# A change to a kernel

A Trainium2 kernel in raw Bass. Each change is traced through the code before it is run; then its result is given, and at the end why.

## The inputs

From the reference program:

~~~python
kernel_name = 'mk_flamingo_gated_d1_seqx_r8_055a3b'
~~~

The reference program's inputs, by name, type and shape:

~~~text
x: float32 [4, 256, 256]
ctx_2048: float32 [4, 256, 256]
g_xattn: float32 [1]
g_ffn: float32 [1]
L0_xattn_ln_w: float32 [256]
L0_xattn_ln_b: float32 [256]
L0_xattn_wq: float32 [2048, 256]
L0_xattn_wq_scale: float32 []
L0_xattn_q_in_scale: float32 [256]
L0_xattn_wqx: float32 [2048, 256]
L0_xattn_wqx_scale: float32 []
L0_xattn_qx_in_scale: float32 [256]
L0_xattn_wk: float32 [1024, 256]
L0_xattn_wk_scale: float32 []
L0_xattn_k_in_scale: float32 [256]
L0_xattn_wv: float32 [1024, 256]
L0_xattn_wv_scale: float32 []
L0_xattn_v_in_scale: float32 [256]
L0_xattn_w_kv_x: float32 [2048, 256]
L0_xattn_qln_w: float32 [128]
L0_xattn_qln_b: float32 [128]
L0_xattn_kln_w: float32 [128]
L0_xattn_kln_b: float32 [128]
L0_xattn_qxln_w: float32 [128]
L0_xattn_qxln_b: float32 [128]
L0_xattn_kxln_w: float32 [128]
L0_xattn_kxln_b: float32 [128]
L0_xattn_wproj: float32 [256, 4096]
L0_xattn_proj_w_scale: float32 []
L0_xattn_proj_in_scale: float32 []
L0_xattn_proj_smooth: float32 [4096]
L0_ffn_w_gate: float32 [256, 8]
L0_ffn_w1: float32 [8, 256, 512]
L0_ffn_w3: float32 [8, 256, 512]
L0_ffn_w2: float32 [8, 512, 256]
~~~

## The kernel

This version passes the check below. Parts that the changes do not touch are left out, as marked.

~~~python
from collections import namedtuple
from contextlib import ExitStack
import concourse.bass as bass
from concourse import mybir
P = 128
F32, F32R = mybir.dt.float32, mybir.dt.float32r
BF16, F16, I16 = mybir.dt.bfloat16, mybir.dt.float16, mybir.dt.int16
ALU = mybir.AluOpType
ACT = mybir.ActivationFunctionType
AX = mybir.AxisListType.X
EPS = 1e-5
FP8_MAX = 448.0
# ... lines 13 to 24 left out
def attention(nc, x, ctxT, wT, wkvT, wpT, cols, eye, w_gate, tables, firsts, acc, attn_gate, ident, col, half, spare, row_norm,
              route, x_hat, out, expert_w, early, w1, w3, w2):
    B, S, H = x.shape
# ... lines 28 to 37 left out
    with es:
        def sb(name, shape, dt=F32):
            return es.enter_context(nc.sbuf_tensor(name, shape, dt))
        def sem(name):
            return es.enter_context(nc.semaphore(name))
# ... lines 43 to 57 left out
        in_scale = sb("in_scale", [P, 8])
        in_shift = sb("in_shift", [P, 8])
# ... lines 60 to 73 left out
        shared = sb("shared", [P, 2 * 2 * S + 3 * HC])
        qk = shared[:, 2 * 2 * S:]
        ctx_raw = shared[:, 0:KT * T].rearrange("p (k t) -> p k t", k=KT)
        qk_hi = sb("qk_hi", [P, 4 * HC], F32R)
        qk_lo = sb("qk_lo", [P, 4 * HC], F32R)
        k_next = sb("k_next", [P, B, ST, D])
        v_hi = sb("v_hi", [P, B, ST, 3 * D], F32R)
        v_lo = sb("v_lo", [P, B, ST, 3 * D], F32R)
        nmax = sb("nmax", [P, 2, 2])
        psumm = sb("psumm", [P, 2, 2])
        rsum = sb("rsum", [P, 2, 2])
        probs = shared[:, 0:2 * 2 * S].rearrange("p (s t) -> p s t", s=2)
        pt_hi = sb("pt_hi", [P, ST * 2, S], F32R)
        pt_lo = sb("pt_lo", [P, ST * 2, S], F32R)
        y_bf = sb("y_bf", [P, 2, 2 * S], BF16)
        late_home = [k_next[:, 2].rearrange("p s d -> p (s d)"), k_next[:, 3].rearrange("p s d -> p (s d)"),
                     start[:, QN - 2 * D:QN], route.table[:, 0:2 * D]]
        in_home = start[:, QN - NC_C * D:QN - NC_C * D + 2 * S].bitcast(BF16).rearrange("p (a c) -> p a c", a=2)
        cq = sb("cq", [P, 2, 2, 2 * S], F32R)
        other_junk = [y_bf[:, i, :].rearrange("p (n d) -> p n d", d=D) for i in range(2)]
        no_row = y_bf[:, 0, :].bitcast(F32)
        v0_raw = shared[:, KT * T:KT * T + KT * D].rearrange("p (k d) -> p k d", k=KT)
        v0_w = cq[:, 1, 0, :].rearrange("p (n k d) -> p n k d", n=2, k=KT)
        gate = sb("gate", [P, 4])
        early_at, early_pick, early_row, early_slot = early_tiles(early, NT, route.gate_w.shape[2])
        pj_a, pj_b = bank("pj_a"), bank("pj_b")
        s_bank = [bank("s_0"), bank("s_1")]
        t_bank = [bank("t_0"), route.bank]
        o_bank, acc_bank = bank("o_bank"), bank("acc_bank")
        cols_loaded = sem("cols_loaded")
        x_loaded = [sem(f"x_loaded_{c}") for c in range(3)]
        ctx_loaded = [sem(f"ctx_loaded_{c}") for c in range(3)]
        w_loaded, wp_loaded = sem("w_loaded"), sem("wp_loaded")
        consts_ready, ln_stats, ln_chain, ln_rstd = sem("consts_ready"), sem("ln_stats"), sem("ln_chain"), sem("ln_rstd")
        z_ready, zt_done = sem("z_ready"), sem("zt_done")
        xq_y, xq_clip, xq_grid, xq_ready = sem("xq_y"), sem("xq_clip"), sem("xq_grid"), sem("xq_ready")
        first_centred, own_q_centred, first_q_ready, first_widened, next_widened = (
            sem("first_centred"), sem("own_q_centred"), sem("first_q_ready"), sem("first_widened"), sem("next_widened"))
        ln_shift_part, ln_shift = sem("ln_shift_part"), sem("ln_shift")
        ctx_hi_done, ctx_split = sem("ctx_hi_done"), sem("ctx_split")
        w_summed, w_centred = sem("w_summed"), sem("w_centred")
        w_hi_done, w_ready = sem("w_hi_done"), sem("w_ready")
        wp_hi_done, wp_ready = sem("wp_hi_done"), sem("wp_ready")
        pj_done, stats_ready, var_eps, rstd_ready, normq_done, normkv_done = (
            sem("pj_done"), sem("stats_ready"), sem("var_eps"), sem("rstd_ready"),
            sem("normq_done"), sem("normkv_done"))
        tq_done, aff_done, qhi_done, khi_done, ksplit_done, qsplit_done, xsplit_done = (
            sem("tq_done"), sem("aff_done"), sem("qhi_done"), sem("khi_done"), sem("ksplit_done"),
            sem("qsplit_done"), sem("xsplit_done"))
        scores_done, max_done, exp_done, rsum_ready, probs_ready = (
            sem("scores_done"), sem("max_done"), sem("exp_done"), sem("rsum_ready"), sem("probs_ready"))
        pt_done, pthi_done, ptlo_done = sem("pt_done"), sem("pthi_done"), sem("ptlo_done")
        pv_done, o_read, clip_done, grid_done, cq_done = (
            sem("pv_done"), sem("o_read"), sem("clip_done"), sem("grid_done"), sem("cq_done"))
        tile_out, counted = sem("tile_out"), sem("counted")
        place_chain, early_placed, tops_found = sem("place_chain"), sem("early_placed"), sem("tops_found")
        out_done, acc_read = sem("out_done"), sem("acc_read")
        gated, x_reloaded, x1_ready = sem("gated"), sem("x_reloaded"), sem("x1_ready")
        x1_stats, x1_mean, x1_eps, x1_rstd_ready = sem("x1_stats"), sem("x1_mean"), sem("x1_eps"), sem("x1_rstd_ready")
        xnt_turned, xnt_ready, logits_done, capped = sem("xnt_turned"), sem("xnt_ready"), sem("logits_done"), sem("capped")
        choice_chain, chosen_ready = sem("choice_chain"), sem("chosen_ready")
        act_gate, w_meaned, w_scales_ready = sem("act_gate"), sem("w_meaned"), sem("w_scales_ready")
        ones_set, inverted = sem("ones_set"), sem("inverted")
        v0_loaded, v0_scaled, v0_high, v0_ready = sem("v0_loaded"), sem("v0_scaled"), sem("v0_high"), sem("v0_ready")
        v0_done, v0_copied, v0_split = sem("v0_done"), sem("v0_copied"), sem("v0_split")
        pool_gate, var_eps0 = sem("pool_gate"), sem("var_eps0")
        U = B * G
        CENTRED = (NC_C + 1, NC_C - 1)
        FIRST_PARTS = (2, 0, 3, 1)
        SCALES = ((0, 1, 2, 3, 4, 4, 5, None), (0, 1, 2, 3, 5, None, 7, 7))
        pt_bank, hd_bank = t_bank
        E = route.gate_w.shape[2]
        T_LANE, T_PLACE, T_BEFORE = firsts[0], firsts[4], firsts[-1]
        xnT = [start[:, b * KT * S:(b + 1) * KT * S].rearrange("p (k t) -> p k t", k=KT) for b in range(B)]
        HATS = [range(2 * b, 2 * b + 2) for b in range(B - 1)] + [range(NT - 2, NT - 1), range(NT - 1, NT)]
        RANKED = (range(0, NT - 2 * ST), range(NT - 2 * ST, NT - ST), range(NT - ST, NT))
# ... lines 150 to 152 left out
        def input_tile(n):
            c = min(n // 8, 2)
            i, w = n - 8 * c, (chunks[c][1] - chunks[c][0]) * P
            typ, k = (i // KT, i % KT) if c < 2 else (i % 4, i // 4)
            if c < 2:
                return c, typ * KT + k, t_bank[c][:, k * w:(k + 1) * w], homes[c].bitcast(BF16)[:, i * w:(i + 1) * w]
            return c, typ * KT + k, t_bank[k][:], late_home[i - 4].bitcast(BF16) if i >= 4 else (y_bf, in_home)[i % 2][:, i // 2, :]
# ... lines 160 to 172 left out
        def later_blocks(g):
            return (4, 5, 6) if g % 2 == 0 else (4, 6, 7) if g + 1 < G else (4, 6)
# ... lines 175 to 194 left out
        def _(sp):
# ... lines 196 to 198 left out
            def load_w(g):
# ... lines 200 to 206 left out
                for blk, src, at, n in both + own:
                    sp.dma_start(w_raw[:, :, blk * D:(blk + n) * D], src[:, :, at:at + n * D]).then_inc(w_loaded, 16)
# ... lines 209 to 260 left out
        def _(pe):
# ... lines 262 to 322 left out
            def turn_heads(u, b, i, to=hd_bank):
                if i < 2:
                    pe.wait_ge((normq_done, normkv_done)[i], 2 * u + 2)
                if u > 0:
                    pe.wait_ge(aff_done, 3 * u + i)
                for j, blk in enumerate(((0, 1), (4, 5), (2, 3))[i]):
                    for st in range(ST):
                        c = (j * ST + st) * P
                        ahead = blk == 4 and u // B % 2 == 1
                        n = k_next[:, b, st, :] if ahead else qn[:, b % 2, st, blk * D:(blk + 1) * D]
                        m = pe.transpose(to[:, c:c + P], n, ident[:])
                m.then_inc(tq_done, 1)
# ... lines 335 to 367 left out
            def turn_input(c):
                pe.wait_ge(z_ready, c + 1)
                if c == 2:
                    pe.wait_ge(xq_y, 16)
# ... lines 372 to 375 left out
                m.then_inc(zt_done, 1)
            pe.wait_ge(cols_loaded, 32)
            turn_input(0)
            turn_input(1)
            pe.wait_ge(first_widened, 2)
            pe.wait_ge(first_q_ready, 1)
            for n in range(2):
                project_q(0, 0, 0, n, early_banks[n][0], 0)
            pe.wait_ge(first_widened, 3)
            pe.wait_ge(w_ready, 1)
            pe.wait_ge(ctx_split, 1)
            for n in range(2):
                project_kv(0, 0, 0, n, early_banks[n][1], 0)
            pe.wait_ge(next_widened, 2)
            project_q(1, 0, 1, 0, o_bank, 0)
            pe.wait_ge(next_widened, 3)
            pe.wait_ge(ctx_split, 2)
            project_kv(1, 0, 1, 0, acc_bank, 0)
            turn_input(2)
            turn_heads(0, 0, 0, s_bank[0])
            turn_heads(0, 0, 1, s_bank[1])
            turn_heads(0, 0, 2, pj_b)
            project_q(1, 0, 1, 1, pj_a, 1)
            scores(0, 0, 0, 0)
            scores(0, 0, 0, 1)
            pe.wait_ge(aff_done, 3)
            project_kv(1, 0, 1, 1, pj_b, 1)
            pe.wait_ge(xq_y, 20)
            turn_probs(0, 0, 0)
            scores(0, 0, 1, 0)
            scores(0, 0, 1, 1)
            turn_probs(0, 0, 1)
            pe.wait_ge(v0_ready, 1)
            pe.wait_ge(xq_ready, 2)
            pe.wait_ge(normq_done, 3)
            project_v0(o_bank, 0)
            pe.wait_ge(xq_y, 24)
            turn_heads(1, 1, 0)
            pe.wait_ge(next_widened, 11)
# ... lines 415 to 422 stand in the diff
            project_kv(2, 0, 2, 1, pj_b, 4)
            turn_heads(1, 1, 2)
            pe.wait_ge(normq_done, 5)
            values(0, 0, 0)
            def step(g, par, b):
                u = 4 * g + b
                gv, pv, bv = later(g, par, b, 2)
                bh = later(g, par, b, 1)[2]
                g1, p1, b1 = later(g, par, b, -1)
                g2, p2, b2 = later(g, par, b, -2)
                if above(u, 0):
                    turn_probs(u - 1, 1, 0)
                scores(u, b, 0, 0)
                scores(u, b, 0, 1)
                if below(u + 1):
                    turn_heads(u + 1, bh, 0)
                if below(u + 2):
                    if bv == 0:
                        pe.wait_ge(w_ready, gv + 1)
                    project_q(u + 2, pv, bv, 0)
                if above(u, 0):
                    turn_probs(u - 1, 1, 1)
                if below(u + 2):
                    project_kv(u + 2, pv, bv, 0)
                if above(u, 1):
                    out_project(g2, p2, b2, u - 2, 1)
                if below(u + 1):
                    turn_heads(u + 1, bh, 1)
                if above(u, 0):
                    values(u - 1, b1, 1)
                turn_probs(u, 0, 0)
                scores(u, b, 1, 0)
# ... lines 455 to 458 left out
                if below(u + 1):
                    turn_heads(u + 1, bh, 2)
# ... lines 461 to 510 left out
            turn_heads(30, 2, 0)
# ... lines 512 to 517 left out
            turn_heads(30, 2, 1)
# ... lines 519 to 521 left out
            turn_heads(30, 2, 2)
# ... lines 523 to 529 left out
            turn_heads(31, 3, 0)
            scores(30, 2, 0, 1)
            scores(30, 2, 1, 0)
            turn_heads(31, 3, 1)
            values(29, 1, 1)
            turn_probs(30, 0, 0)
            turn_heads(31, 3, 2)
# ... lines 537 to 577 left out
        def _(act):
            def square_q(v, st, src=pj_a, junk=sq_junk[:, 0:4]):
                act.wait_ge(pj_done, 2 * (2 * v + st) + 1 if above(v, 0) else st + 1)
                for j in range(4):
                    act.activation(junk[:, j, :], src[:, j * D:(j + 1) * D], ACT.Square, scale=float(D) ** -0.5,
                                   accum_out=ssq[:, st, j:j + 1])
            def square_kv(v, b, st, src=pj_b, junk=sq_junk[:, 4:]):
                act.wait_ge(pj_done, 2 * (2 * v + st) + 2 if above(v, 0) else st + 3)
                even, _, _, n = pair_of(v)
                for j in range(3 if even else 1):
                    act.activation(junk[:, j, :], src[:, j * D:(j + 1) * D], ACT.Square, scale=float(D) ** -0.5,
# ... lines 589 to 592 left out
                act.copy(v_hi[:, b, st, 0:vs], src[:, first:first + vs]).then_inc(stats_ready, 1)
            def copy_v0(half, src):
                act.wait_ge(v0_done, half + 1)
                act.copy(v_hi[:, 2 * half:2 * half + 2, :, 2 * D:3 * D],
                         src[:].rearrange("p (b s d) -> p b s d", b=2, s=ST)).then_inc(v0_copied, 1)
            def exps(u, a, st):
                f = 4 * u + 2 * a + st
                act.wait_ge(max_done, f + 1)
                if above(f, 1):
                    act.wait_ge(pt_done, f - 1)
                for h in range(2):
                    e = act.activation(probs[:, st, h * S:(h + 1) * S], s_bank[st][:, h * S:(h + 1) * S], ACT.Exp,
                                       bias=nmax[:, st, h:h + 1], accum_out=psumm[:, st, h:h + 1])
                e.then_inc(exp_done, 1)
            def probs_hi(u, a, st):
                act.wait_ge(pt_done, 4 * u + 2 * a + st + 1)
                if u > U - 4:
                    act.wait_ge(pv_done, 2 * u + a)
                act.copy(pt_hi[:, :, st * P:(st + 1) * P],
                         turned(u, a, st)[:].rearrange("p (n s) -> p n s", n=4)).then_inc(pthi_done, 1)
            def affine(u, i, src=hd_bank):
                act.wait_ge(tq_done, 3 * u + i + 1)
                at = (0, 2 * HC, HC)[i]
                for w, c0, n in (((0, 0, HC),), ((2, 0, S), (3, S, S)), ((1, 0, HC),))[i]:
                    m = act.activation(qk[:, at + c0:at + c0 + n], src[:, c0:c0 + n], ACT.Identity,
                                       scale=head_w[:, 2 * w:2 * w + 1], bias=head_w[:, 2 * w + 1:2 * w + 2])
                m.then_inc(aff_done, 1)
# ... lines 620 to 632 left out
            def weights_hi(g, par, c):
                if g == 0:
                    act.wait_ge((own_q_centred, w_centred, first_centred, first_centred)[c], 1 + c // 3)
# ... lines 636 to 645 left out
            def affine_in(n):
                c, col_i, src, to = input_tile(n)
                act.wait_ge(zt_done, c + 1)
# ... lines 649 to 652 left out
                act.activation(to, src, ACT.Identity, scale=in_scale[:, col_i:col_i + 1],
                               bias=in_shift[:, col_i:col_i + 1]).then_inc(xq_y, 1)
# ... lines 655 to 658 left out
            def square(n):
                v, st = n // ST, n % ST
                if n >= 1:
                    act.wait_ge(stats_ready, n)
                if n >= 2:
                    act.wait_ge(rstd_ready, n - 1)
                square_q(v, st, early_banks[n][0])
                square_kv(v, v, st, early_banks[n][1])
            def widen_first(m):
                _, _, y, to = input_part(m)
                act.wait_ge(xq_grid, m + 1)
                act.activation(to, y.rearrange("p (k t) -> p k t", k=to.shape[1]), ACT.Copy, scale=1.0 / GRID).then_inc(first_widened, 1)
# ... lines 671 to 677 left out
                affine_in(n)
            weights_hi(0, 0, 2)
            weights_hi(0, 0, 0)
            for n in range(8, 10):
                affine_in(n)
            widen_first(0)
            widen_first(1)
            weights_hi(0, 0, 3)
            for n in range(10, 12):
                affine_in(n)
            weights_hi(0, 0, 1)
            split_ctx(0)
            widen_first(2)
            square_q(0, 0, early_banks[0][0])
            for n in range(12, 16):
                affine_in(n)
            split_ctx(1)
            square_kv(0, 0, 0, early_banks[0][1])
            square_q(0, 1, early_banks[1][0], other_junk[0])
            square_kv(0, 0, 1, early_banks[1][1], other_junk[1])
            row_scale(2)
            split_ctx(2)
            act.wait_ge(v0_scaled, 1)
            act.copy(v0_w[:, 0], v0_raw).then_inc(v0_high, 1)
            affine(0, 0, s_bank[0])
            act.wait_ge(v0_ready, 1)
            affine(0, 1, s_bank[1])
            act.wait_ge(ctx_split, 3)
            affine(0, 2, pj_b)
            for n in range(16, 20):
                affine_in(n)
            exps(0, 0, 0)
# ... lines 710 to 725 stand in the diff
            affine(1, 1)
            copy_v0(1, s_bank[1])
            weights_hi(1, 1, 2)
            weights_hi(1, 1, 3)
            act.wait_ge(stats_ready, 5)
            square_q(2, 1)
            square_kv(2, 2, 1)
            smooth(0, 0, 0)
            def prepare(g, b, place):
                if 0 < g < G - 1 and b < 2:
                    weights_hi(g + 1, (g + 1) % 2, 2 * b + place)
            def step(g, par, b):
                u = 4 * g + b
                bv = (b + 2) % B
                g1 = later(g, par, b, -1)[0]
                affine(u, 2)
                if above(u, 0):
                    probs_hi(u - 1, 1, 0)
                prepare(g, b, 0)
                exps(u, 0, 0)
                if below(u + 1):
                    affine(u + 1, 0)
                if above(u, 0):
                    probs_hi(u - 1, 1, 1)
                if below(u + 2):
                    square_q(u + 2, 0)
                    square_kv(u + 2, bv, 0)
                prepare(g, b, 1)
                exps(u, 0, 1)
                if above(u, 0):
                    smooth(g1, u - 1, 1)
                probs_hi(u, 0, 0)
                if below(u + 1):
                    affine(u + 1, 1)
                exps(u, 1, 0)
                probs_hi(u, 0, 1)
# ... lines 762 to 764 left out
                exps(u, 1, 1)
# ... lines 766 to 778 left out
            affine(29, 2)
            probs_hi(28, 1, 0)
            exps(29, 0, 0)
            probs_hi(28, 1, 1)
            affine(30, 0)
            square_q(31, 0)
            square_kv(31, 3, 0)
            exps(29, 0, 1)
            exps(29, 1, 0)
            probs_hi(29, 0, 0)
            smooth(G - 1, 28, 1)
            affine(30, 1)
            probs_hi(29, 0, 1)
            affine(30, 2)
            square_q(31, 1)
            square_kv(31, 3, 1)
            exps(29, 1, 1)
            probs_hi(29, 1, 0)
            exps(30, 0, 0)
            smooth(G - 1, 29, 0)
            probs_hi(29, 1, 1)
            affine(31, 0)
            exps(30, 0, 1)
            affine(31, 1)
            smooth(G - 1, 29, 1)
            probs_hi(30, 0, 0)
            exps(30, 1, 0)
            probs_hi(30, 0, 1)
            affine(31, 2)
            exps(30, 1, 1)
            probs_hi(30, 1, 0)
            smooth(G - 1, 30, 0)
            probs_hi(30, 1, 1)
            exps(31, 0, 0)
            exps(31, 0, 1)
            smooth(G - 1, 30, 1)
            probs_hi(31, 0, 0)
            probs_hi(31, 0, 1)
            exps(31, 1, 0)
            exps(31, 1, 1)
            smooth(G - 1, 31, 0)
            probs_hi(31, 1, 0)
            probs_hi(31, 1, 1)
# ... lines 822 to 833 left out
        def _(dve):
            def head_bc(r, n):
                return r.rearrange("p (n o) -> p n o", o=1).broadcast_to([P, n, D])
            def normalise_q(v, b, st, src=pj_a):
                dve.wait_ge(rstd_ready, 2 * v + st + 1)
                dve.tensor_tensor(qn[:, b % 2, st, 0:4 * D].rearrange("p (n d) -> p n d", d=D),
                                  src[:].rearrange("p (n d) -> p n d", d=D), head_bc(rstd[:, st, 0:4], 4),
                                  ALU.mult).then_inc(normq_done, 1)
            def normalise_kv(v, b, st, src=pj_b):
                dve.wait_ge(rstd_ready, 2 * v + st + 1)
                even, _, _, n = pair_of(v)
                if even:
                    dve.tensor_scalar(k_next[:, b, st, :], src[:, 0:D], rstd[:, st, 4:5], None, ALU.mult)
                    dve.tensor_tensor(qn[:, b % 2, st, 4 * D:6 * D].rearrange("p (n d) -> p n d", d=D),
                                      src[:, D:3 * D].rearrange("p (n d) -> p n d", d=D),
                                      head_bc(rstd[:, st, 5:7], 2), ALU.mult)
                else:
                    dve.tensor_scalar(qn[:, b % 2, st, 5 * D:6 * D], src[:, 0:D], rstd[:, st, 4:5], None, ALU.mult)
                first, vs = (3 * D, D) if even else (D, D + n)
                dve.tensor_tensor(v_lo[:, b, st, 0:vs], src[:, first:first + vs], v_hi[:, b, st, 0:vs].bitcast(F32),
                                  ALU.subtract).then_inc(normkv_done, 1)
            def rest_v0(half, src):
                dve.wait_ge(v0_copied, half + 1)
                at = slice(2 * half, 2 * half + 2)
                dve.tensor_tensor(v_lo[:, at, :, 2 * D:3 * D], src[:].rearrange("p (b s d) -> p b s d", b=2, s=ST),
# ... lines 859 to 876 left out
            def row_sum(u, a, st):
                dve.wait_ge(exp_done, 4 * u + 2 * a + st + 1)
                dve.reciprocal(rsum[:, st, :], psumm[:, st, :]).then_inc(rsum_ready, 1)
            def probs_lo(u, a, st):
                dve.wait_ge(pthi_done, 4 * u + 2 * a + st + 1)
                c = slice(st * P, (st + 1) * P)
                dve.tensor_tensor(pt_lo[:, :, c], turned(u, a, st)[:].rearrange("p (n s) -> p n s", n=4),
                                  pt_hi[:, :, c].bitcast(F32), ALU.subtract).then_inc(ptlo_done, 1)
            def quantise(u, a):
# ... lines 886 to 890 left out
                dve.tensor_scalar(y.bitcast(I16), y.bitcast(I16), ROUND7, -ROUND7, ALU.add, ALU.add).then_inc(grid_done, 1)
            def accumulate(u, b):
# ... lines 893 to 896 left out
                else:
                    dve.tensor_tensor(a, acc_bank[:], a, ALU.add).then_inc(acc_read, 1)
            def accumulate_last(st):
                dve.wait_ge(tile_out, st + 1)
                a = acc[:, NT - ST + st, :]
                dve.tensor_tensor(a, s_bank[st][:, 0:H], a, ALU.add).then_inc(acc_read, 1)
            def x1_tiles(n):
                tiles = HATS[n]
# ... lines 905 to 907 left out
                for t in tiles:
                    dve.scalar_tensor_tensor(x1[:, t, :], acc[:, t, :], attn_gate[:, 0:1], x1[:, t, :],
                                             ALU.mult, ALU.add).then_inc(x1_ready, 1)
                for t in tiles:
                    dve.wait_ge(x1_ready, t + 1)
                    dve.bn_stats(x1_stat6[:, t, :], x1[:, t, :]).then_inc(x1_stats, 1)
                for t in tiles:
# ... lines 915 to 921 left out
            def sum_weights(g, k):
                n = CENTRED[g % 2]
                dve.wait_ge(w_loaded, loaded_w(g))
                dve.tensor_reduce(w_sum[:, k, 0:n], w_raw[:, k, 0:n * D].rearrange("p (n d) -> p n d", d=D), AX,
                                  ALU.add).then_inc(w_summed, 1)
                dve.wait_ge(w_summed, KT * g + (1 - k if g == 0 else k) + 1)
                dve.tensor_scalar(w_mean[:, k, 0:n], w_sum[:, k, 0:n], -1.0 / D, None, ALU.mult).then_inc(w_meaned, 1)
            def centre_weights(g, k, blocks):
                dve.wait_ge(w_meaned, KT * g + (1 - k if g == 0 else k) + 1)
                for n in blocks:
                    w, at = w_raw[:, k, n * D:(n + 1) * D], SCALES[g % 2][n]
                    if n < CENTRED[g % 2]:
                        m = dve.tensor_scalar(w, w, w_mean[:, k, n:n + 1], w_scale[:, k, at:at + 1], ALU.add, ALU.mult)
                    else:
                        m = dve.tensor_scalar(w, w, w_scale[:, k, at:at + 1], None, ALU.mult)
                if n == later_blocks(g)[-1]:
                    m.then_inc(w_centred, 1)
                elif g == 0 and n == 3:
                    m.then_inc(own_q_centred, 1)
            def weights_lo(g, par, c):
                dve.wait_ge(w_hi_done, 4 * g + (FIRST_PARTS.index(c) if g == 0 else c) + 1)
                k, c0 = c // 2, (c % 2) * BLK // 2
                c1 = min(c0 + BLK // 2, width(g))
                m = dve.tensor_tensor(w_ring[:, par, 1, k, c0:c1], w_raw[:, k, c0:c1],
                                      w_ring[:, par, 0, k, c0:c1].bitcast(F32), ALU.subtract)
                if c == (1 if g == 0 else 3):
                    m.then_inc(w_ready, 1)
                elif g == 0 and c == 0:
                    m.then_inc(first_q_ready, 1)
            def row_stats(c):
                tiles = range(*chunks[c])
                dve.wait_ge(x_loaded[c], 16)
                for t in tiles:
                    dve.bn_stats(stat6[:, t, :], acc[:, t, :]).then_inc(ln_chain, 1)
                dve.wait_ge(ln_chain, tiles[-1] + 1)
                for t in tiles:
                    m = dve.bn_aggr(mv[:, t, :], stat6[:, t, :])
                m.then_inc(ln_stats, 1)
            def row_normalise(c):
                dve.wait_ge(ln_rstd, c + 1)
                for t in range(*chunks[c]):
                    m = dve.tensor_scalar(acc[:, t, :], acc[:, t, :], mv[:, t, 0:1], lnr[:, t:t + 1], ALU.subtract, ALU.mult)
                m.then_inc(z_ready, 1)
            def clip_in(m):
                tiles, y, to, _ = input_part(m)
                dve.wait_ge(xq_y, tiles)
                dve.tensor_scalar(to, y, -CLIP, CLIP, ALU.max, ALU.min).then_inc(xq_clip, 1)
            def round_in(m):
                to = input_part(m)[2].bitcast(I16)
                dve.wait_ge(xq_clip, m + 1)
                dve.tensor_scalar(to, to, ROUND7, -ROUND7, ALU.add, ALU.add).then_inc(xq_grid, 1)
            def quantise_in(first, last):
                for m in range(first, last):
                    clip_in(m)
                    if m > first:
                        round_in(m - 1)
                round_in(last - 1)
            def widen_next(m):
                _, _, y, to = input_part(m)
                dve.wait_ge(xq_grid, m + 1)
                dve.tensor_scalar(to, y.rearrange("p (k t) -> p k t", k=to.shape[1]), 1.0 / GRID, None, ALU.mult).then_inc(next_widened, 1)
            def ctx_rest(c):
                dve.wait_ge(ctx_hi_done, c + 1)
                t = slice(chunks[c][0] * P, chunks[c][1] * P)
                dve.tensor_tensor(ctx_lo[:, :, t], ctx_raw[:, :, t], ctx_hi[:, :, t].bitcast(F32),
                                  ALU.subtract).then_inc(ctx_split, 1)
            dve.memset(route.ones[:], 1.0).then_inc(route.tables_cast, 1)
            dve.memset(route.bias[:], (P - 1) / 2.0 / P).then_inc(route.tables_cast, 1)
            dve.memset(half[:], -0.5).then_inc(ones_set, 1)
            dve.memset(w_scale[:], 1.0).then_inc(ones_set, 1)
            row_stats(0)
            dve.wait_ge(cols_loaded, 32)
            dve.reciprocal(inv_in[:], col[:, C_INS:C_INS + 8]).then_inc(inverted, 1)
            dve.reciprocal(inv_smooth[:], col[:, C_SMOOTH:C_SMOOTH + 32]).then_inc(inverted, 1)
            for i in range(4):
                dve.tensor_scalar(head_w[:, 2 * i:2 * i + 2], col[:, C_HLN + 2 * i:C_HLN + 2 * i + 2],
                                  float(D) ** -0.5 if i < 2 else 1.0, None, ALU.mult)
            dve.wait_ge(inverted, 2)
            dve.tensor_scalar(inv_smooth[:], inv_smooth[:], GRID, None, ALU.mult)
            for i in range(4):
                v = inv_in[:, i * KT:(i + 1) * KT]
                dve.scalar_tensor_tensor(in_scale[:, i * KT:(i + 1) * KT], v, GRID, col[:, C_LNW:C_LNW + KT], ALU.mult, ALU.mult)
                m = dve.scalar_tensor_tensor(in_shift[:, i * KT:(i + 1) * KT], v, GRID, col[:, C_LNB:C_LNB + KT],
# ... lines 1005 to 1018 left out
            centre_weights(0, 0, (0, 1, 2, 3))
# ... lines 1020 to 1022 left out
            centre_weights(0, 0, later_blocks(0))
# ... lines 1024 to 1027 left out
            row_stats(2)
            quantise_in(4, 6)
            widen_next(4)
            widen_next(5)
            ctx_rest(1)
            quantise_in(6, 7)
            widen_next(6)
            dve.wait_ge(v0_loaded, 16)
            dve.tensor_tensor(v0_raw, v0_raw, w_scale[:, :, 7:8].broadcast_to([P, KT, D]), ALU.mult).then_inc(v0_scaled, 1)
            dve.wait_ge(xq_ready, 1)
            normalise_q(0, 0, 0, early_banks[0][0])
            normalise_kv(0, 0, 0, early_banks[0][1])
            quantise_in(7, 8)
            normalise_q(0, 0, 1, early_banks[1][0])
            normalise_kv(0, 0, 1, early_banks[1][1])
            dve.wait_ge(v0_high, 1)
            dve.tensor_tensor(v0_w[:, 1], v0_raw, v0_w[:, 0].bitcast(F32), ALU.subtract).then_inc(v0_ready, 1)
            ctx_rest(2)
            split_heads(0, 0, 0)
            split_heads(0, 0, 1)
            for k in range(KT):
                sum_weights(1, k)
            row_max(0, 0, 0)
            row_max(0, 0, 1)
            split_heads(0, 0, 2)
            row_sum(0, 0, 0)
            row_sum(0, 0, 1)
            quantise_in(8, 12)
            for m in range(8, 12):
                widen_next(m)
            row_max(0, 1, 0)
            row_max(0, 1, 1)
            probs_lo(0, 0, 0)
# ... lines 1061 to 1077 stand in the diff
            split_heads(1, 1, 0)
            normalise_q(2, 2, 0, o_bank)
            normalise_kv(2, 2, 0, acc_bank)
            split_heads(1, 1, 1)
            weights_lo(1, 1, 2)
            weights_lo(1, 1, 3)
            rest_v0(1, s_bank[1])
            dve.wait_ge(gated, 1)
            dve.tensor_tensor(gate[:, 1:2], col[:, C_SCAL + S_PROJ:C_SCAL + S_PROJ + 1],
                              col[:, C_SCAL + S_PIN:C_SCAL + S_PIN + 1], ALU.mult).then_inc(gated, 1)
            dve.wait_ge(gated, 2)
            dve.tensor_tensor(attn_gate[:], gate[:, 0:1], gate[:, 1:2], ALU.mult).then_inc(gated, 1)
            def prepare(g, par, b, place):
                parts = {0: (0, 1), 2: (2, 3)}
                if place in (0, 2, 1) and 0 < g < G - 1 and b == 0:
                    centre_weights(g + 1, 1, parts[place] if place in parts else later_blocks(g + 1))
                if place in (0, 2, 1) and g + 2 < G and b == 3:
                    centre_weights(g + 2, 0, parts[place] if place in parts else later_blocks(g + 2))
                if place in (2, 3) and g + 2 < G and b == 2:
                    sum_weights(g + 2, place - 2)
                if place in (1, 3) and 0 < g < G - 1 and b < 2:
                    for c in (((), (0, 1)), ((2,), (3,)))[b][place // 2]:
                        weights_lo(g + 1, 1 - par, c)
            def step(g, par, b):
                u = 4 * g + b
                bv, bh = (b + 2) % B, (b + 1) % B
                prepare(g, par, b, 0)
                if below(u + 1):
                    normalise_q(u + 1, bh, 1)
                row_max(u, 0, 0)
                if above(u, 0):
                    probs_lo(u - 1, 1, 0)
                if below(u + 1):
                    normalise_kv(u + 1, bh, 1)
                row_sum(u, 0, 0)
                row_max(u, 0, 1)
                split_heads(u, b, 2)
                if above(u, 0):
                    quantise(u - 1, 0)
                    probs_lo(u - 1, 1, 1)
# ... lines 1118 to 1122 left out
                row_sum(u, 0, 1)
# ... lines 1124 to 1126 left out
                probs_lo(u, 0, 0)
# ... lines 1128 to 1131 left out
                row_sum(u, 1, 0)
                probs_lo(u, 0, 1)
# ... lines 1134 to 1138 left out
                row_sum(u, 1, 1)
# ... lines 1140 to 1146 left out
            def find_top(part):
                tiles = RANKED[part]
# ... lines 1149 to 1151 left out
                for t in tiles:
                    m = dve.max(route.top[:, t, :], route.cap[:, t, :])
                link(m)
                for t in tiles:
                    m = dve.max_index(route.top_i[:, t, :], route.top[:, t, :], route.cap[:, t, :])
                m.then_inc(tops_found, 1)
            def choose(part):
                tiles = RANKED[part]
                n, c = len(tiles), slice(tiles[0], tiles[-1] + 1)
# ... lines 1161 to 1166 left out
                dve.tensor_tensor(route.chosen[:, c], route.pick[:, 0, c], route.pick[:, 1, c], ALU.add).then_inc(chosen_ready, 1)
# ... lines 1168 to 1172 left out
            def first_places():
# ... lines 1174 to 1176 left out
                for j in range(TOP):
                    m = dve.scalar_tensor_tensor(early_pick[:, j, c], route.bank[:, NT * E:(NT + n) * E]
                                                 .rearrange("p (t e) -> p t e", e=E), -(P - 1) / 2.0, route.pick[:, j, c], ALU.add, ALU.mult)
                place_link(m)
                place_link(dve.tensor_reduce(early_row[:, :, c], early_pick[:, :, c], AX, ALU.add))
                place_link(dve.tensor_scalar(early_slot[:, :, c], early_row[:, :, c], ROWS, ROWS, ALU.add, ALU.subtract))
# ... lines 1183 to 1187 left out
            probs_lo(28, 1, 0)
# ... lines 1189 to 1191 left out
            row_sum(29, 0, 0)
            probs_lo(28, 1, 1)
            row_max(29, 1, 0)
            split_heads(30, 2, 0)
            row_sum(29, 0, 1)
            accumulate(27, 3)
            normalise_q(31, 3, 0)
            row_sum(29, 1, 0)
            probs_lo(29, 0, 0)
            normalise_kv(31, 3, 0)
            split_heads(30, 2, 1)
            probs_lo(29, 0, 1)
# ... lines 1204 to 1207 left out
            row_sum(29, 1, 1)
            probs_lo(29, 1, 0)
            normalise_q(31, 3, 1)
            normalise_kv(31, 3, 1)
            row_sum(30, 0, 0)
            quantise(29, 0)
            probs_lo(29, 1, 1)
# ... lines 1215 to 1218 left out
            row_sum(30, 0, 1)
            x1_tiles(0)
            probs_lo(30, 0, 0)
            row_sum(30, 1, 0)
            quantise(29, 1)
            probs_lo(30, 0, 1)
            row_max(30, 1, 1)
            split_heads(31, 3, 1)
            row_sum(30, 1, 1)
            split_heads(31, 3, 2)
            probs_lo(30, 1, 0)
# ... lines 1230 to 1232 left out
            probs_lo(30, 1, 1)
            row_sum(31, 0, 0)
            accumulate(29, 1)
            row_sum(31, 0, 1)
# ... lines 1237 to 1239 left out
            probs_lo(31, 0, 0)
            probs_lo(31, 0, 1)
            row_sum(31, 1, 0)
            quantise(30, 1)
            x1_normalise(0)
            row_sum(31, 1, 1)
            x1_normalise(1)
            quantise(31, 0)
            probs_lo(31, 1, 0)
            probs_lo(31, 1, 1)
# ... lines 1250 to 1270 left out
        def _(pool):
# ... lines 1272 to 1275 left out
            def power(v, st):
# ... lines 1277 to 1279 left out
                pool.tensor_scalar(rstd[:, st, c], ssq[:, st, c], EPS, 1.0, ALU.add, ALU.mult).then_inc(var_eps, 1)
# ... lines 1281 to 1302 left out
            def x1_power(n):
# ... lines 1304 to 1306 left out
                pool.tensor_scalar(r, x1_mv[:, t, 1], EPS, 1.0, ALU.add, ALU.mult).then_inc(x1_eps, 1)
# ... lines 1308 to 1316 left out
            def wp_lo(g, par, a):
                wait(wp_hi_done, 2 * g + a + 1)
                n = slice(2 * a, 2 * a + 2)
                m = pool.tensor_tensor(wp_ring[:, par, 1, n], wp_raw[:, n], wp_ring[:, par, 0, n].bitcast(F32),
                                       ALU.subtract)
                if a == 1:
                    m.then_inc(wp_ready, 1)
            def row_power(c):
                t = slice(*chunks[c])
                pool.wait_ge(ln_stats, c + 1)
                pool.tensor_scalar(lnr[:, t], mv[:, t, 1], 1.0 + EPS, EPS * EPS, ALU.mult, ALU.add).then_inc(var_eps0, 1)
# ... lines 1328 to 1333 left out
                pool.wait_ge(ln_shift_part, 1)
                pool.tensor_scalar(ln_mr[:, t], ln_mr[:, t], -1.0, 1.0, ALU.mult, ALU.mult).then_inc(ln_shift, 1)
            def centre_first():
                pool.wait_ge(w_meaned, 1)
                pool.wait_ge(w_scales_ready, 1)
                for n in range(CENTRED[0]):
                    w, at = w_raw[:, 1, n * D:(n + 1) * D], SCALES[0][n]
                    m = pool.tensor_scalar(w, w, w_mean[:, 1, n:n + 1], w_scale[:, 1, at:at + 1], ALU.add, ALU.mult)
                    if n in (3, CENTRED[0] - 1):
                        m.then_inc(first_centred, 1)
            def widen_in(m):
                _, _, y, to = input_part(m)
                pool.wait_ge(xq_grid, m + 1)
                pool.tensor_scalar(to, y.rearrange("p (k t) -> p k t", k=to.shape[1]), 1.0 / GRID, 1.0,
                                   ALU.mult, ALU.mult).then_inc(xq_ready, 1)
            pool.wait_ge(ones_set, 1)
            row_power(0)
            row_power(1)
            centre_first()
            widen_in(3)
            row_power(2)
            row_shift(2)
            power(0, 0)
            power(0, 1)
            widen_in(7)
            heads_hi(0, 0, 0)
            wp_hi(0, 0, 0)
            wp_hi(0, 0, 1)
            heads_hi(0, 0, 2)
            scale_probs(0, 0, 0)
            pool.wait_ge(normkv_done, 1)
            power(1, 0)
            scale_probs(0, 0, 1)
# ... lines 1367 to 1377 stand in the diff
                prep = below(4 * g + 4)
                if above(u, 0):
                    scale_probs(u - 1, 1, 1)
                heads_hi(u, b, 2)
                scale_probs(u, 0, 0)
                if below(u + 1):
                    heads_hi(u + 1, bh, 0)
                if above(u, 0):
                    widen(u - 1, b1, 0)
                if below(u + 2):
                    power(u + 2, 0)
                scale_probs(u, 0, 1)
                if prep and b >= 2:
                    wp_hi(g + 1, 1 - par, b - 2)
                    wp_lo(g + 1, 1 - par, b - 2)
                if above(u, 0):
                    widen(u - 1, b1, 1)
                scale_probs(u, 1, 0)
                if below(u + 2):
                    power(u + 2, 1)
            steps(step)
            heads_hi(29, 1, 2)
            scale_probs(28, 1, 1)
            scale_probs(29, 0, 0)
            heads_hi(30, 2, 0)
            power(31, 0)
            scale_probs(29, 0, 1)
            scale_probs(29, 1, 0)
            widen(28, 0, 0)
            heads_hi(30, 2, 2)
            widen(28, 0, 1)
            power(31, 1)
            scale_probs(29, 1, 1)
# ... lines 1411 to 1438 left out
def experts(nc, expert_w, early, firsts, out, acc, ident, route, x_hat, SLOTS, inner):
# ... lines 1440 to 1442 left out
    I = inner
    IT = I // P
    es = ExitStack()
    with es:
        def sb(name, shape, dt=F32):
            return es.enter_context(nc.sbuf_tensor(name, shape, dt))
        def sem(name):
            return es.enter_context(nc.semaphore(name))
# ... lines 1451 to 1475 left out
        at_place, _, early_row, _ = early_tiles(early, NT, E)
# ... lines 1477 to 1539 left out
        def _(sp):
            sp.wait_ge(scattered, 16 * SLOTS)
        @block.tensor
        def _(pe):
# ... lines 1544 to 1628 left out
        def _(act):
# ... lines 1630 to 1671 left out
        def _(dve):
# ... lines 1673 to 1684 left out
            link(dve.tensor_scalar(rows_of[:], y_bank[0][:, 2 * NT * E:(2 * NT + 1) * E], ROWS, ROWS, ALU.add, ALU.subtract))
            link(dve.tensor_tensor(pairs[:], table[:, T_BEFORE8:T_BEFORE8 + E * E].rearrange("p (e f) -> p e f", f=E),
                                   over_rows(rows_of[:], E), ALU.mult))
            link(dve.tensor_reduce(first_row[:], pairs[:], AX, ALU.add))
            link(dve.scalar_tensor_tensor(row[:], y_bank[0][:, NT * E:2 * NT * E].rearrange("p (t e) -> p t e", e=E),
                                          -(P - 1) / 2.0, over_rows(first_row[:]), ALU.add, ALU.add))
            link(dve.tensor_tensor(row_pick[:].rearrange("p j t e -> p j (t e)"), pick[:].rearrange("p j t e -> p j (t e)"),
                                   row[:].rearrange("p (o t) e -> p o (t e)", o=1).broadcast_to([P, TOP, NT * E]), ALU.mult))
            link(dve.tensor_reduce(row_f[:].rearrange("p j t -> p (j t)"), row_pick[:].rearrange("p j t e -> p (j t) e"), AX, ALU.add))
            rows = row_f[:].rearrange("p j t -> p (j t)")
            link(dve.tensor_scalar(row_slot[:], rows, ROWS, ROWS, ALU.add, ALU.subtract))
            link(dve.tensor_tensor(row_place[:], rows, row_slot[:], ALU.subtract))
            dve.tensor_scalar(off_place[:], row_place[:], -1.0, table[:, T_ROW:T_ROW + 1], ALU.mult, ALU.add)
# ... lines 1698 to 1708 left out
            link(dve.tensor_tensor(end_row[:], first_row[:], rows_of[:], ALU.add))
# ... lines 1710 to 1712 left out
            link(dve.tensor_reduce(slot_f[:], passed[:], AX, ALU.add))
            dve.tensor_scalar(slot_expert[:], slot_f[:], float(E - 1), None, ALU.min).then_inc(slots_known, 1)
            dve.wait_ge(tokens_found, 1)
            dve.tensor_scalar(slot_token[:], y_bank[1][:, 0:SLOTS], table[:, T_ROW:T_ROW + 1], NT * P + (P - 1) / 2.0,
                              ALU.add, ALU.add).then_inc(tokens_known, 1)
            dve.wait_ge(exped, 1)
            dve.wait_ge(route.f_gated, 1)
            link(dve.tensor_reduce(total[:], prob[:, :, 0:E], AX, ALU.add))
# ... lines 1721 to 1749 left out
            def last_rows():
                tokens = [v[:].rearrange("p t e -> p (t e)")[:, 0:E * E:E + 1] for v in (chosen, row)]
                link(dve.tensor_scalar(last_start[:], end_row[:], -float(P), None, ALU.add))
# ... lines 1753 to 1755 left out
                link(dve.scalar_tensor_tensor(late[:], last_start[:], -(P - 1) / 2.0, tokens[1], ALU.add, ALU.is_le))
                dve.tensor_tensor(in_last[:], late[:], tokens[0], ALU.mult).then_inc(last_known, 1)
            def fill_places():
                dve.wait_ge(last_known, 1)
                dve.wait_ge(last_ranked, 1)
                link(dve.scalar_tensor_tensor(fill_place[:], y_bank[1][:, SLOTS:SLOTS + E], -1.0, over[:], ALU.mult, ALU.add))
                link(dve.scalar_tensor_tensor(fill_place[:], in_last[:], float(NT * P), fill_place[:], ALU.mult, ALU.add))
                link(dve.tensor_scalar(fill_place[:], fill_place[:], table[:, T_ROW:T_ROW + 1], (P + 1) / 2.0, ALU.add, ALU.add))
                link(dve.tensor_scalar(fill_off[:], fill_place[:], -1.0, table[:, T_ROW:T_ROW + 1], ALU.mult, ALU.add))
# ... lines 1765 to 1774 left out
            def out_rows_known():
                dve.wait_ge(fill_found, 1)
                link(dve.tensor_tensor(row_out[:], y_bank[1][:, SLOTS:2 * SLOTS], slot_token[:], ALU.add))
                link(dve.tensor_scalar(wrap[:], row_out[:], float(NT * P), -float(NT * P), ALU.is_ge, ALU.mult))
                dve.tensor_tensor(slot_out[:], row_out[:], wrap[:], ALU.add).then_inc(out_known, 1)
# ... lines 1780 to 1822 left out
        def _(pool):
# ... lines 1824 to 1836 left out
            def scatter(n, par):
# ... lines 1838 to 1840 left out
                pool.indirect_dma_start(out_rows, bass.IndirectOffsetOnAxis(ap=slot_out[:, n:n + 1], axis=0),
                                        y_sb[:, par, :], None, compute_op=ALU.add).then_inc(scattered, 16)
# ... lines 1843 to 1852 left out
def early_tiles(early, tiles, experts):
    n = TOP * tiles
    at = early[:, 0:n * P // 2].bitcast(BF16).rearrange("p (j t c) -> p j t c", j=TOP, t=tiles)
    first = n * P // 2
    pick = early[:, first:first + n * experts].rearrange("p (j t e) -> p j t e", j=TOP, t=tiles)
# ... lines 1858 to 1862 left out
def block_kernel(nc, x, ctxT, wT, wkvT, wpT, cols, eye, w_gate, w1, w3, w2, tables, out):
    B, S, H = x.shape
# ... lines 1865 to 1869 left out
    with es:
# ... lines 1871 to 1881 left out
            before=sb("before", [P, P], BF16), bias=sb("bias", [P, E], BF16), cap=sb("cap", [P, T, E]), top=sb("top", [P, T, 8]),
            top_i=sb("top_i", [P, T, 8], mybir.dt.uint32), top_f=sb("top_f", [P, T, TOP]), pick=sb("pick", [P, TOP, T, E]),
            chosen=sb("chosen", [P, T, E], BF16), gap=sb("gap", [P, T, E + TOP]), fgate=sb("fgate", [P, 1]),
            bank=es.enter_context(nc.psum_tensor("route_bank", [P, 512], F32)),
# ... lines 1886 to 1888 left out
        with nc.sbuf_tensor("expert_w", home, F32) as expert_w:
            with nc.sbuf_tensor("early_gap", [P, EARLY_AT - home[1]], F32):
                with nc.sbuf_tensor("early", [P, EARLY], F32) as early:
# ... lines 1892 to 1903 left out
    earlier = np.tril(np.ones((experts, experts), np.float32), -1)
# ... lines 1905 to 1945 left out
~~~

## The check

Each version is built for the chip and then run in the instruction-level simulator with its race detector on. The run must end, and the outputs must be finite and agree with the reference within bounds. A version can fail by a data race, a semaphore race, a deadlock, NaN or inf, wrong values, a read of memory that it has not written, or a refusal by the build. The simulator fills memory that was never written with NaN and refuses most reads of bytes that still belong to an earlier tile.

## Change 1, to the kernel above

~~~diff
--- before.py
+++ after.py
@@ -415,8 +415,8 @@
             pe.wait_ge(ctx_split, 3)
             pe.wait_ge(v0_split, 1)
             project_q(2, 0, 2, 0, o_bank, 3)
+            turn_heads(1, 1, 1)
             project_kv(2, 0, 2, 0, acc_bank, 3)
-            turn_heads(1, 1, 1)
             pe.wait_ge(exp_done, 4)
             project_v0(s_bank[1], 1)
             project_q(2, 0, 2, 1, pj_a, 4)
@@ -710,16 +710,16 @@
             exps(0, 0, 1)
             square(2)
             probs_hi(0, 0, 0)
+            square(3)
+            exps(0, 1, 0)
             for n in range(20, 24):
                 affine_in(n)
-            exps(0, 1, 0)
-            square(3)
+            probs_hi(0, 0, 1)
             exps(0, 1, 1)
-            probs_hi(0, 0, 1)
             copy_v0(0, o_bank)
+            affine(1, 0)
             weights_hi(1, 1, 0)
             weights_hi(1, 1, 1)
-            affine(1, 0)
             act.wait_ge(stats_ready, 4)
             square_q(2, 0, o_bank)
             square_kv(2, 2, 0, acc_bank)
@@ -1061,17 +1061,18 @@
             dve.wait_ge(xq_ready, 2)
             normalise_q(1, 1, 0, early_banks[2][0])
             normalise_kv(1, 1, 0, early_banks[2][1])
+            centre_weights(1, 0, (0, 1, 2, 3))
+            row_sum(0, 1, 0)
             quantise_in(12, 16)
             for m in range(12, 16):
                 widen_next(m)
-            probs_lo(0, 0, 1)
-            row_sum(0, 1, 0)
-            centre_weights(1, 0, (0, 1, 2, 3) + later_blocks(1))
             dve.wait_ge(next_widened, 11)
             normalise_q(1, 1, 1)
             normalise_kv(1, 1, 1)
+            probs_lo(0, 0, 1)
             rest_v0(0, o_bank)
             row_sum(0, 1, 1)
+            centre_weights(1, 0, later_blocks(1))
             centre_weights(1, 1, (0, 1, 2, 3) + later_blocks(1))
             weights_lo(1, 1, 0)
             weights_lo(1, 1, 1)
@@ -1367,11 +1368,11 @@
             pool.wait_ge(normkv_done, 2)
             power(1, 1)
             scale_probs(0, 1, 0)
+            wp_lo(0, 0, 0)
             heads_hi(1, 1, 0)
             power(2, 0)
-            wp_lo(0, 0, 0)
+            wp_lo(0, 0, 1)
             power(2, 1)
-            wp_lo(0, 0, 1)
             def step(g, par, b):
                 u = 4 * g + b
                 b1, bh = (b - 1) % B, (b + 1) % B
~~~

### Trace

1. Hunks, in order.
   - PE: `turn_heads(1, 1, 1)` (hd_bank, tq_done) moves ahead of `project_kv(2, 0, 2, 0, acc_bank, 3)`.
   - ACT: `square(3)` (pj_a/pj_b, ssq, v_hi, stats_ready) and `exps(0, 1, 0)` go ahead of `affine_in(20..23)`. `probs_hi(0, 0, 1)` goes ahead of `exps(0, 1, 1)`, and `affine(1, 0)` ahead of `weights_hi(1, 1, 0)`.
   - DVE: `centre_weights(1, 0, ...)` is split in two. `row_sum(0, 1, 0)` moves before `quantise_in(12, 16)`. `probs_lo(0, 0, 1)` moves after `normalise_kv(1, 1, 1)`.
   - Pool: `wp_lo(0, 0, 0)` goes ahead of `heads_hi(1, 1, 0)`, and `wp_lo(0, 0, 1)` ahead of `power(2, 1)`.

2. PE, turn_heads(1,1,1). It waits normkv_done 4 and aff_done 3+1 = 4. aff_done 4 comes from ACT `affine(1, 0)`, which waits tq_done 4, set by `turn_heads(1, 1, 0)` earlier on PE. Could ACT be stuck before it on pj_done 10, from the projection now behind the turn? `square_kv(2, 2, 0, acc_bank)` stands after affine(1,0) in ACT order, so no cycle. hd_bank is overwritten only after aff_done 4, when its reader has completed. tq_done still counts 4, 5, 6 and pj_done keeps its order.

3. ACT, square(3). It waits stats_ready 3 (square(2)), rstd_ready 2 (`power(0, 1)`), and pj_done 7 and 8. Count 8 is `project_kv(1, 0, 1, 1, pj_b, 1)`, which PE issues after aff_done 3 and before any wait for xq_y 20 or 24. ACT has finished affine(0,2) by then. ssq[:, 1] is free by rstd_ready 2. The junk from square(2) is covered by stats_ready 3, since that increment sits on a later instruction of the in-order queue.

4. ACT, exps(0,1,0), f = 2. It waits max_done 3 and pt_done 1. max_done 3 is `row_max(0, 1, 0)`, which DVE runs after `quantise_in(8, 12)`. Does that need a tile from 20..23, now behind the exp? `input_part` is left out. The printed counts are chunk 2 with eight tiles (16..23) and eight parts (8..15), so one tile per part. Parts 8..11 then need xq_y 17..20, all supplied by `for n in range(16, 20)`. The left-out helper leaves a small doubt, but the numbers agree.

5. affine_in(20..23) now runs later. Its source is hd_bank, and PE rewrites that only after `pe.wait_ge(xq_y, 24)`. Its homes include k_next[:, 2], k_next[:, 3] and the tail of `start[:, 0:QN]`. The DVE writes that might reuse the tail follow `dve.wait_ge(next_widened, 11)`, still in place before normalise_q(1,1,1). next_widened is 3 + 4 + 4 = 11. Nothing before xq_y 24 on DVE needs work from ACT after it: row_sum(0,1,0) needs exp_done 3, which ACT gives before the affines.

6. row_sum(0,1,0) overwrites rsum[:, 0]. The old reader is Pool scale_probs(0,0,0). exps(0,1,0) waited pt_done 1, hence turn_probs(0,0,0), which consumes the scaled rows; exp_done 3 carries this to DVE. rsum_ready order is unchanged.

7. probs_hi(0,0,1) waits pt_done 2. PE turn_probs(0,0,1) needs Pool scale_probs(0,0,1), behind power(1,0) (square(2)) and normkv_done 1. None needs exps(0,1,1). DVE probs_lo(0,0,1) waits pthi_done 2 and now follows normalise_q(1,1,1), which needs rstd_ready 4 from `power(1, 1)`, fed by square(3) and normkv_done 2. Both come earlier. Could PE overwrite pt_bank before the delayed read? Its next printed operations are project_v0 on o_bank and turn_heads on hd_bank, then `pe.wait_ge(v0_split, 1)`. That increment comes from rest_v0(0), issued after probs_lo(0,0,1); the waits inside turn_probs are left out.

8. v0 chain. copy_v0(0) waits v0_done 1; PE needs normq_done 3 for it, from normalise_q(1,1,0). rest_v0(0) waits v0_copied 1. Before copy_v0, ACT needs max_done 4 and pt_done 2. All are upstream, so the chain drains.

9. affine(1,0) writes the q part of qk. Its tq_done 4 follows normq_done 4, and DVE issued split_heads(0,0,0..2) before that, so the old q values are consumed. weights_hi uses w_raw and w_ring only.

10. centre_weights split. The first call waits w_meaned 2+0+1 = 3 and scales blocks 0..3. n ends at 3 and g = 1, so nothing increments. The second covers `(4, 6, 7)` and increments w_centred once at 7. Each block is scaled once, and weights_hi(1,1,*) stays behind the same count.

11. Pool. wp_lo(0,0,a) waits wp_hi_done 1 and 2, from wp_hi earlier on the same queue. It cannot block heads_hi or power, and wp_ready still comes once, at a = 1.

12. Weighing. No cycle, lost increment or unguarded overwrite appears. The riskiest access is the delayed DVE read of pt_bank in probs_lo(0,0,1), held by `pe.wait_ge(v0_split, 1)` for the printed PE operations that follow it. Next is exps(0,1,0) ahead of the last affines, resting on one tile per part. The forecast is that it passes.

Verdict before the run: it passes the check (chance of passing: 88 in 100).

### Result

The version passed the check. It also gave the right result on a Trainium2 chip.

## Why change 1 passed

A near version failed with a data race:

~~~text
PsumBankConflict: PSUM bank conflict (core 0): DVE READ(route_bank) and the earlier Activation READ(route_bank) both use PSUM bank 0, partitions 0-31, and nothing orders them: the earlier instruction is Activation instruction #80 and engine DVE is only synchronized with Activation instructions through #70.
Prior Instruction I-5162 : ACT Activation wait:S[zt_done]>=3 out=[dt.bfloat16@k_next_set+1536:[[2048, 128], [1, 512]]] in=[dt.float32@route_bank_set:[[512, 128], [1, 512]], dt.float32@in_shift_set+3:[[8, 128], [1, 1]], dt.float32@in_scale_set+3:[[8, 128], [1, 1]], 0] func=ActivationFunctionType.Identity  update:S[xq_y]++1
[cut]
~~~

From that version to this one (the hunks that bear on the fault; 3 others are left out):

~~~diff
--- before.py
+++ after.py
@@ -410,12 +410,11 @@
             pe.wait_ge(normq_done, 3)
             project_v0(o_bank, 0)
-            pe.wait_ge(xq_y, 22)
-            pe.wait_ge(late_y, 2)
+            pe.wait_ge(xq_y, 24)
             turn_heads(1, 1, 0)
-            turn_heads(1, 1, 1)
             pe.wait_ge(next_widened, 11)
             pe.wait_ge(ctx_split, 3)
             pe.wait_ge(v0_split, 1)
             project_q(2, 0, 2, 0, o_bank, 3)
+            turn_heads(1, 1, 1)
             project_kv(2, 0, 2, 0, acc_bank, 3)
             pe.wait_ge(exp_done, 4)
@@ -713,17 +712,17 @@
             probs_hi(0, 0, 0)
             square(3)
-            for n in range(20, 22):
+            exps(0, 1, 0)
+            for n in range(20, 24):
                 affine_in(n)
-            exps(0, 1, 0)
+            probs_hi(0, 0, 1)
             exps(0, 1, 1)
-            probs_hi(0, 0, 1)
             copy_v0(0, o_bank)
+            affine(1, 0)
             weights_hi(1, 1, 0)
             weights_hi(1, 1, 1)
-            affine(1, 0)
-            affine(1, 1)
             act.wait_ge(stats_ready, 4)
             square_q(2, 0, o_bank)
             square_kv(2, 2, 0, acc_bank)
+            affine(1, 1)
             copy_v0(1, s_bank[1])
             weights_hi(1, 1, 2)
@@ -964,14 +963,7 @@
                     m = dve.tensor_scalar(acc[:, t, :], acc[:, t, :], mv[:, t, 0:1], lnr[:, t:t + 1], ALU.subtract, ALU.mult)
                 m.then_inc(z_ready, 1)
-            def affine_late(n):
-                _, col_i, src, to = input_tile(n)
-                dve.wait_ge(zt_done, 3)
-                dve.tensor_scalar(to, src, in_scale[:, col_i:col_i + 1], in_shift[:, col_i:col_i + 1], ALU.mult, ALU.add).then_inc(late_y, 1)
             def clip_in(m):
                 tiles, y, to, _ = input_part(m)
-                if m < 14:
-                    dve.wait_ge(xq_y, tiles)
-                else:
-                    dve.wait_ge(late_y, m - 13)
+                dve.wait_ge(xq_y, tiles)
                 dve.tensor_scalar(to, y, -CLIP, CLIP, ALU.max, ALU.min).then_inc(xq_clip, 1)
             def round_in(m):
@@ -1070,6 +1062,6 @@
             normalise_q(1, 1, 0, early_banks[2][0])
             normalise_kv(1, 1, 0, early_banks[2][1])
-            affine_late(22)
-            affine_late(23)
+            centre_weights(1, 0, (0, 1, 2, 3))
+            row_sum(0, 1, 0)
             quantise_in(12, 16)
             for m in range(12, 16):
~~~

The easiest break is `t_bank[1]`, which is `route.bank` and also `hd_bank`. `input_tile` sends tiles 20 to 23 there, and `exps(0, 1, 0)` now delays their reads. The near version read tiles 20 and 21 on ACT and 22 and 23 on DVE with `affine_late`, whose only wait was `dve.wait_ge(zt_done, 3)`. That orders the reads behind PE's transposes, not behind ACT. I-5162 writes `k_next_set+1536` with column 3, which is `affine_in(21)`. The DVE instruction is not named; likely it is `affine_late(22)`. DVE was synchronised with ACT through #70, and the read was #80.

The rule is the PSUM page's: two engines may not use one bank and quadrant together, reads against reads included. The message applies it.

Here `for n in range(20, 24):` keeps all four reads on ACT's in-order queue. `dve.wait_ge(xq_y, tiles)` holds the clips, which use the copied tiles. `pe.wait_ge(xq_y, 24)` keeps `turn_heads(1, 1, 0)` off the bank until all 24 increments. The new exp does not block them in a circle: part 11 needs only `xq_y` 20, given before it.

The trace in hindsight. Steps 4 and 5 carry the outcome: parts 8 to 11 need `xq_y` 17 to 20, and PE waits for 24 before rewriting `hd_bank`. On the bank itself, step 5 asked only about PE's rewrite, not whether DVE reads it beside ACT, which is what the near run shows. Step 12 ranked `pt_bank` as riskiest instead. Step 4's count of one tile per part is supported by the near diff, where `m < 14` used `xq_y` and parts 14 and 15 waited `late_y, m - 13`, one tile each; for parts 8 to 11 `input_part` stays unprinted. Step 7 relied on the unprinted bodies of `turned` and `turn_probs` and on `rest_v0`'s unprinted increment; step 9 on part of `weights_hi`; step 6 on `scale_probs`. The pass closes these only as far as the run saw.

To carry over. When reads of one PSUM bank are delayed or divided between ScalarE and VectorE, check that something orders the two engines against each other on that bank, reads included; a shared wait on the TensorE producer does not.
